# A change to a kernel

A Trainium2 kernel in Tile. Each change is traced through the code before it is run; then its result is given, and at the end why.

## The inputs

From the reference program:

~~~python
kernel_name = 'mk_macaron_d1_jaxref_r4_9d4e77'
~~~

The reference program's inputs, by name, type and shape:

~~~text
L0_attn_x: float32 [8, 512, 256]
L0_attn_weight: float32 [4096, 256]
L0_ffn_wqkv: float32 [2, 256, 1536]
L0_ffn_q_scale: float32 [2, 64]
L0_ffn_k_scale: float32 [2, 64]
L0_ffn_wo: float32 [2, 512, 256]
L0_ffn_ln_g: float32 [2, 256]
L0_ffn_ln_b: float32 [2, 256]
L0_ffn_w1: float32 [2, 256, 1364]
L0_ffn_b1: float32 [2, 1364]
L0_ffn_w2: float32 [2, 682, 256]
L0_ffn_b2: float32 [2, 256]
~~~

## The kernel

This version passes the check below.

~~~python
from contextlib import ExitStack
import concourse.bass as bass
import concourse.tile as tile
from concourse import mybir
from concourse.masks import make_identity
from concourse._compat import with_exitstack
F32 = mybir.dt.float32
AF = mybir.ActivationFunctionType
ALU = mybir.AluOpType
AX = mybir.AxisListType
PSUM = bass.MemoryType.PSUM
P = 128
B, N, D = 8, 512, 256
NT = N // P
DEPTH, HEADS, DH, WINDOW = 2, 8, 64, 128
INNER = HEADS * DH
NPAIR = HEADS // 2
HID = int(D * 4 * 2 / 3)
NHC = -(-HID // P)
LAST = HID - (NHC - 1) * P
QK_SCALE = 8.0
AH, AHD = 16, 16
NEG = -1.0e30
NVEC = 4 + 2 * NHC
@with_exitstack
def macaron(ctx: ExitStack, tc: tile.TileContext, x, weight, wqkv, wo, w1, w2, b2, vecs, qk_scales, rotary, out):
    nc = tc.nc
    const = ctx.enter_context(tc.tile_pool(name="const", bufs=1))
    xpool = ctx.enter_context(tc.tile_pool(name="xpool", bufs=1))
    wpool = ctx.enter_context(tc.tile_pool(name="wpool", bufs=1))
    small = ctx.enter_context(tc.tile_pool(name="small", bufs=4))
    ypool = ctx.enter_context(tc.tile_pool(name="ypool", bufs=4))
    zpool = ctx.enter_context(tc.tile_pool(name="zpool", bufs=4))
    ps1 = ctx.enter_context(tc.tile_pool(name="ps1", bufs=4, space=PSUM))
    ps2 = ctx.enter_context(tc.tile_pool(name="ps2", bufs=2, space=PSUM))
    xs = []
    for b in range(B):
        xs.append(xpool.tile([P, NT, D], F32, tag=f"x{b}", name=f"x{b}"))
    def load_x(b):
        nc.sync.dma_start(out=xs[b], in_=x[b].rearrange("(t p) c -> p t c", p=P))
    def load_weights(pool, l):
        wq = pool.tile([P, 2, 3 * INNER], F32, tag=f"wqkv{l}", name=f"wqkv{l}")
        for part in range(3):
            cols = slice(part * INNER, (part + 1) * INNER)
            nc.sync.dma_start(out=wq[:, :, cols], in_=wqkv[l, :, cols].rearrange("(k p) f -> p k f", p=P))
        o = pool.tile([P, NPAIR, D], F32, tag=f"wo{l}", name=f"wo{l}")
        nc.sync.dma_start(out=o, in_=wo[l].rearrange("(k p) f -> p k f", p=P))
        up = pool.tile([P, 2, 2 * HID], F32, tag=f"w1{l}", name=f"w1{l}")
        nc.sync.dma_start(out=up, in_=w1[l].rearrange("(k p) f -> p k f", p=P))
        down = pool.tile([P, NHC, D], F32, tag=f"w2{l}", name=f"w2{l}")
        nc.gpsimd.memset(down[:, NHC - 1, :], 0.0)
        full = (NHC - 1) * P
        nc.sync.dma_start(out=down[:, : NHC - 1, :], in_=w2[l, :full, :].rearrange("(k p) f -> p k f", p=P))
        nc.sync.dma_start(out=down[:LAST, NHC - 1, :], in_=w2[l, full:, :])
        nc.sync.dma_start(out=down[LAST : LAST + 1, NHC - 1, :], in_=b2[l : l + 1, :])
        return wq, o, up, down
    load_x(0)
    weights = [load_weights(wpool, 0), None]
    tabs, vec = [], []
    for l in range(DEPTH):
        tab = const.tile([P, NT, 2, 2, DH], F32, tag=f"tab{l}", name=f"tab{l}")
        nc.scalar.dma_start(out=tab.rearrange("p t a s d -> p (t a s d)"), in_=rotary)
        sc = const.tile([P, 2, 2, DH], F32, tag=f"scales{l}", name=f"scales{l}")
        nc.scalar.dma_start(out=sc.rearrange("p a s d -> p (a s d)"), in_=qk_scales[l : l + 1, :].partition_broadcast(P))
        ve = const.tile([P, NVEC], F32, tag=f"vec{l}", name=f"vec{l}")
        nc.scalar.dma_start(out=ve, in_=vecs[l])
        vec.append(ve)
        for t in range(NT):
            nc.gpsimd.tensor_mul(tab[:, t], tab[:, t], sc)
        tabs.append(tab)
    ident = const.tile([P, P], F32, tag="ident")
    make_identity(nc, ident)
    nhalf = const.tile([P, 2 * HEADS], F32, tag="nhalf")
    nc.gpsimd.memset(nhalf, -0.5)
    mask = const.tile([P, 2, P], F32, tag="mask")
    nc.gpsimd.memset(mask, 0.0)
    nc.gpsimd.affine_select(
        out=mask[:, 0, :], in_=mask[:, 0, :], compare_op=ALU.is_ge, fill=NEG, base=0, pattern=[[1, P]], channel_multiplier=-1
    )
    nc.gpsimd.affine_select(
        out=mask[:, 1, :], in_=mask[:, 1, :], compare_op=ALU.is_ge, fill=NEG, base=0, pattern=[[-1, P]], channel_multiplier=1
    )
    def layernorm_stats(halves):
        mv = small.tile([P, NT, 2], F32, tag="mv")
        for t, pieces in enumerate(halves):
            st = small.tile([P, len(pieces), 6], F32, tag="bnst")
            for i, piece in enumerate(pieces):
                nc.vector.bn_stats(st[:, i, :], piece)
            nc.vector.bn_aggr(mv[:, t, :], st.rearrange("p a b -> p (a b)"))
        ve = small.tile([P, NT], F32, tag="ve")
        nc.vector.tensor_scalar_add(ve, mv[:, :, 1], 1e-5)
        rstd = small.tile([P, NT], F32, tag="rstd")
        nc.gpsimd.tensor_tensor(rstd, ve, nhalf[:, :NT], ALU.pow)
        return mv, rstd
    def normalize(dst, src, mv, rstd, t):
        nc.vector.tensor_scalar(dst, src, mv[:, t, 0:1], rstd[:, t : t + 1], ALU.subtract, ALU.mult)
    def layernorm(src):
        mv, rstd = layernorm_stats([[src[:, t, :]] for t in range(NT)])
        y = ypool.tile([P, NT, D], F32, tag="y")
        for t in range(NT):
            normalize(y[:, t, :], src[:, t, :], mv, rstd, t)
        return y
    def transposed(src, c):
        pt = ps1.tile([P, NT, P], F32, tag="ps1")
        for t in range(NT):
            nc.tensor.transpose(pt[:, t, :], src[:, t, c * P : (c + 1) * P], ident)
        return pt.rearrange("p t q -> p (t q)")
    def shifted(src):
        z = zpool.tile([P, N + 1], F32, tag="z")
        nc.gpsimd.memset(z[:, 0:1], 0.0)
        nc.vector.tensor_copy(z[:, 1:], transposed(src, 1))
        return z
    def attention(work, y, l):
        wqkv_sb, wo_sb = weights[l][:2]
        z0 = zpool.tile([P, N + 1], F32, tag="z")
        nc.scalar.copy(z0[:, :N], transposed(y, 0))
        z1 = shifted(y)
        y1 = ypool.tile([P, NT, D], F32, tag="y")
        kT, v = [], []
        for t in range(NT):
            tok = slice(t * P, (t + 1) * P)
            qk = ps2.tile([P, 2, INNER], F32, tag="ps2")
            vp = ps1.tile([P, INNER], F32, tag="ps1")
            for part, dst in ((0, qk[:, 0, :]), (1, qk[:, 1, :]), (2, vp)):
                for c, z in ((0, z0), (1, z1)):
                    nc.tensor.matmul(
                        dst, lhsT=z[:, tok], rhs=wqkv_sb[:, c, part * INNER : (part + 1) * INNER], start=(c == 0), stop=(c == 1)
                    )
            vt = work.tile([P, INNER], F32, tag="v", bufs=3)
            nc.scalar.copy(vt, vp)
            v.append(vt)
            t2 = work.tile([P, 2, HEADS, 2, DH // 2], F32, tag="qk", bufs=4)
            nc.scalar.activation(t2.rearrange("p s h a d -> p (s h a d)"), qk.rearrange("p s f -> p (s f)"), AF.Square)
            ss = small.tile([P, 2 * HEADS], F32, tag="ss")
            nc.vector.reduce_sum(ss, t2.rearrange("p s h a d -> p (s h) (a d)"), axis=AX.X)
            nc.vector.tensor_scalar_max(ss, ss, 1e-24)
            rn = small.tile([P, 2 * HEADS], F32, tag="rn")
            nc.gpsimd.tensor_tensor(rn, ss, nhalf, ALU.pow)
            qn = work.tile([P, 2, HEADS, 2, DH // 2], F32, tag="qk", bufs=4)
            nc.vector.tensor_mul(
                qn.rearrange("p s h a d -> p (s h) (a d)"),
                qk.rearrange("p s (h d) -> p (s h) d", d=DH),
                rn.unsqueeze(2).to_broadcast([P, 2 * HEADS, DH]),
            )
            half = DH // 2
            tb = tabs[l][:, t]
            for a in range(2):
                nc.gpsimd.tensor_mul(
                    t2[:, :, :, a, :],
                    qn[:, :, :, 1 - a, :],
                    tb[:, 1, :, a * half : (a + 1) * half].unsqueeze(2).to_broadcast([P, 2, HEADS, half]),
                )
            qf, tf = (u.rearrange("p s h a d -> p s h (a d)") for u in (qn, t2))
            nc.vector.tensor_mul(qf, qf, tb[:, 0].unsqueeze(2).to_broadcast([P, 2, HEADS, DH]))
            nc.vector.tensor_add(qn, qn, t2)
            qT = work.tile([P, NPAIR, P], F32, tag="qT", bufs=2)
            kt = work.tile([P, NPAIR, P], F32, tag="kT", bufs=3)
            for s, dst in ((0, qT), (1, kt)):
                pt = ps1.tile([P, NPAIR, P], F32, tag="ps1")
                for pr in range(NPAIR):
                    nc.tensor.transpose(pt[:, pr, :], qn[:, s, 2 * pr : 2 * pr + 2].rearrange("p h a d -> p (h a d)"), ident)
                if s == 0:
                    nc.vector.tensor_copy(dst, pt)
                else:
                    nc.scalar.copy(dst, pt)
            kT.append(kt)
            blocks = [1] if t == 0 else [0, 1]
            lo, nk = blocks[0], len(blocks)
            oT = work.tile([P, NPAIR, P], F32, tag="oT", bufs=2)
            po = ps1.tile([P, NPAIR, P], F32, tag="ps1")
            for g in range(2):
                sp = ps2.tile([P, 2, 2, 2, P], F32, tag="ps2")
                for i in range(2):
                    for j in blocks:
                        for par in range(2):
                            rows = slice(par * DH, (par + 1) * DH)
                            nc.tensor.matmul(
                                sp[:, par, i, j, :],
                                lhsT=qT[rows, 2 * g + i, :],
                                rhs=kT[t - 1 + j][rows, 2 * g + i, :],
                                start=True,
                                stop=True,
                            )
                pr_ = work.tile([P, 4, nk, P], F32, tag="p", bufs=3)
                spv = sp.rearrange("p a i j k -> p (a i) j k")[:, :, lo:, :].rearrange("p h j k -> p h (j k)")
                prv = pr_.rearrange("p h j k -> p h (j k)")
                mk = mask[:, lo:, :].rearrange("p j k -> p (j k)").unsqueeze(1).to_broadcast([P, 4, nk * P])
                nc.vector.tensor_add(prv, spv, mk)
                nmax = small.tile([P, 4], F32, tag="nmax")
                nc.vector.tensor_reduce(nmax, prv, AX.X, ALU.max, negate=True)
                rs = small.tile([P, 4], F32, tag="rs")
                for h in range(4):
                    nc.scalar.activation(
                        prv[:, h, :], prv[:, h, :], AF.Exp, bias=nmax[:, h : h + 1], accum_out=rs[:, h : h + 1]
                    )
                ri = small.tile([P, 4], F32, tag="ri")
                nc.vector.reciprocal(ri, rs)
                nc.gpsimd.tensor_mul(prv, prv, ri.unsqueeze(2).to_broadcast([P, 4, nk * P]))
                pT = work.tile([P, 4, nk, P], F32, tag="pT", bufs=2)
                for a in range(2):
                    pt = ps1.tile([P, 2, nk, P], F32, tag="ps1")
                    for i in range(2):
                        for j in range(nk):
                            nc.tensor.transpose(pt[:, i, j, :], pr_[:, 2 * a + i, j, :], ident)
                    if a == 0:
                        nc.vector.tensor_copy(pT[:, 0:2], pt)
                    else:
                        nc.scalar.copy(pT[:, 2:4], pt)
                for i in range(2):
                    for par in range(2):
                        hd = 2 * (2 * g + i) + par
                        for j in range(nk):
                            nc.tensor.matmul(
                                po[par * DH : (par + 1) * DH, 2 * g + i, :],
                                lhsT=v[t - nk + 1 + j][:, hd * DH : (hd + 1) * DH],
                                rhs=pT[:, 2 * par + i, j, :],
                                start=(j == 0),
                                stop=(j == nk - 1),
                            )
            nc.scalar.copy(oT, po)
            py = ps1.tile([P, D], F32, tag="ps1")
            for pr in range(NPAIR):
                nc.tensor.matmul(py, lhsT=oT[:, pr, :], rhs=wo_sb[:, pr, :], start=(pr == 0), stop=(pr == NPAIR - 1))
            nc.vector.tensor_add(y1[:, t, :], py, y[:, t, :])
        return y1
    def glu(work, y1, l, xb, last):
        w1_sb, w2_sb = weights[l][2:]
        z = shifted(y1)
        sh = ps1.tile([P, NT, P], F32, tag="ps1")
        for t in range(NT):
            nc.tensor.transpose(sh[:, t, :], z[:, t * P : (t + 1) * P], ident)
        mv, rstd = layernorm_stats([[y1[:, t, :P], sh[:, t, :]] for t in range(NT)])
        hn = ypool.tile([P, NT, D], F32, tag="y")
        for t in range(NT):
            normalize(hn[:, t, :P], y1[:, t, :P], mv, rstd, t)
            normalize(hn[:, t, P:], sh[:, t, :], mv, rstd, t)
        hT = []
        for c in range(2):
            h = zpool.tile([P, N + 1], F32, tag="z")
            nc.vector.tensor_scalar(
                h[:, :N], transposed(hn, c), vec[l][:, c : c + 1], vec[l][:, 2 + c : 3 + c], ALU.mult, ALU.add
            )
            hT.append(h)
        us = []
        for m in range(NHC):
            n = P if m < NHC - 1 else LAST
            if m % 2 == 0:
                u2 = work.tile([P, 2, N], F32, tag="u", bufs=3)
                us.append(u2)
            u = us[-1][:, m % 2, :]
            if n < P:
                nc.gpsimd.memset(u, 1.0)
            ag = ps2.tile([P, 2, N], F32, tag="ps2")
            for s in (1, 0):
                for c in range(2):
                    at = s * HID + m * P
                    nc.tensor.matmul(
                        ag[:n, s, :], lhsT=w1_sb[:, c, at : at + n], rhs=hT[c][:, :N], start=(c == 0), stop=(c == 1)
                    )
            gl = work.tile([P, N], F32, tag="gl", bufs=2)
            bias = vec[l][:, 4:].rearrange("p (s m) -> p s m", s=2)
            nc.scalar.activation(gl[:n], ag[:n, 1, :], AF.Gelu, bias=bias[:n, 1, m : m + 1])
            nc.vector.scalar_tensor_tensor(u[:n], ag[:n, 0, :], bias[:n, 0, m : m + 1], gl[:n], ALU.add, ALU.mult)
        y2 = ypool.tile([P, NT, D], F32, tag="y")
        for t in range(NT):
            py = ps1.tile([P, D], F32, tag="ps1")
            for m in range(NHC):
                nc.tensor.matmul(
                    py,
                    lhsT=us[m // 2][:, m % 2, t * P : (t + 1) * P],
                    rhs=w2_sb[:, m, :],
                    start=(m == 0),
                    stop=(m == NHC - 1),
                )
            nc.vector.tensor_add(y2[:, t, :], py, y1[:, t, :])
            if last:
                nc.vector.scalar_tensor_tensor(xb[:, t, :], y2[:, t, :], 0.5, xb[:, t, :], ALU.mult, ALU.add)
        return y2
    def ffn(store):
        with tc.tile_pool(name="work", bufs=2) as work, tc.tile_pool(name="w_1", bufs=1) as w_1:
            weights[1] = load_weights(w_1, 1)
            for b in range(B):
                if not store and b + 1 < B:
                    load_x(b + 1)
                y = layernorm(xs[b])
                for l in range(DEPTH):
                    y1 = attention(work, y, l)
                    y = glu(work, y1, l, xs[b], l == DEPTH - 1)
                if store:
                    nc.sync.dma_start(out=out[b].rearrange("(t p) c -> p t c", p=P), in_=xs[b])
    def global_attention():
        with tc.tile_pool(name="gwork", bufs=2) as work, tc.tile_pool(name="gw", bufs=1) as gw:
            wa = []
            for hp in range(AH // 2):
                w = gw.tile([P, 2, 2, D], F32, tag=f"wa{hp}", name=f"wa{hp}")
                for c in range(2):
                    nc.sync.dma_start(
                        out=w[:, c],
                        in_=weight[hp * 2 * D : (hp + 1) * 2 * D, :].rearrange("(h c p) f -> c p h f", h=2, p=P)[c],
                    )
                wa.append(w)
            for b in range(B):
                y = layernorm(xs[b])
                zT = []
                for c in range(2):
                    z = zpool.tile([P, N + 1], F32, tag="z")
                    nc.vector.tensor_copy(z[:, :N], transposed(y, c))
                    zT.append(z)
                hT = work.tile([P, AH // 4, N], F32, tag="hT", bufs=2)
                for t in range(NT):
                    pad = work.tile([P, AH, 32], F32, tag="pad", bufs=2)
                    nc.gpsimd.memset(pad, 0.0)
                    nc.gpsimd.tensor_copy(pad[:, :, :AHD], y[:, t, :].rearrange("p (h d) -> p h d", d=AHD))
                    pt = ps1.tile([P, AH // 4, P], F32, tag="ps1")
                    for g in range(AH // 4):
                        nc.tensor.transpose(pt[:, g, :], pad[:, 4 * g : 4 * g + 4, :].rearrange("p h d -> p (h d)"), ident)
                    nc.scalar.copy(hT[:, :, t * P : (t + 1) * P], pt)
                for hp in range(AH // 2):
                    es, ris = [], []
                    rsum = small.tile([P, 2, NT], F32, tag="rsum")
                    for i in range(2):
                        e = work.tile([P, NT, N], F32, tag="e", bufs=4)
                        es.append(e)
                    for s in range(NT):
                        for i in range(2):
                            h = 2 * hp + i
                            rows = slice(32 * (h % 4), 32 * (h % 4) + AHD)
                            sp = ps1.tile([P, N], F32, tag="ps1")
                            nc.tensor.matmul(
                                sp, lhsT=hT[rows, h // 4, s * P : (s + 1) * P], rhs=hT[rows, h // 4, :], start=True, stop=True
                            )
                            nc.scalar.activation(
                                es[i][:, s, :], sp, AF.Exp, scale=1.0 / AHD**0.5, accum_out=rsum[:, i, s : s + 1]
                            )
                    rinv = small.tile([P, 2, NT], F32, tag="rinv")
                    nc.vector.reciprocal(rinv, rsum)
                    xw = work.tile([P, NT, 2, D], F32, tag="xw", bufs=2)
                    for s in range(NT):
                        pv = ps1.tile([P, 2 * D], F32, tag="ps1")
                        for c in range(2):
                            nc.tensor.matmul(
                                pv,
                                lhsT=zT[c][:, s * P : (s + 1) * P],
                                rhs=wa[hp][:, c].rearrange("p h f -> p (h f)"),
                                start=(c == 0),
                                stop=(c == 1),
                            )
                        nc.vector.tensor_copy(xw[:, s].rearrange("p h f -> p (h f)"), pv)
                    for i in range(2):
                        for t in range(NT):
                            pa = ps2.tile([P, D], F32, tag="ps2")
                            for s in range(NT):
                                nc.tensor.matmul(
                                    pa, lhsT=es[i][:, s, t * P : (t + 1) * P], rhs=xw[:, s, i, :], start=(s == 0), stop=(s == NT - 1)
                                )
                            nc.vector.scalar_tensor_tensor(
                                xs[b][:, t, :], pa, rinv[:, i, t : t + 1], xs[b][:, t, :], ALU.mult, ALU.add
                            )
    ffn(False)
    global_attention()
    ffn(True)
def _rotary():
    import numpy as np
    f32 = np.float32
    idx = np.arange(0, DH, 2, dtype=f32)
    inv_freq = (f32(1.0) / f32(10000.0) ** (idx / f32(DH))).astype(f32)
    t = np.arange(N, dtype=f32)
    freqs = (t[:, None] * inv_freq[None, :]).astype(f32)
    freqs = np.concatenate([freqs, freqs], axis=-1)
    base = ((idx + f32(0.4 * DH)) / f32(1.4 * DH)).astype(f32)
    power = ((t - f32(N // 2)) / f32(WINDOW // 2)).astype(f32)
    scale = (base[None, :] ** power[:, None]).astype(f32)
    scale = np.concatenate([scale, scale], axis=-1)
    cos, sin = np.cos(freqs), np.sin(freqs)
    sin = np.concatenate([-sin[:, : DH // 2], sin[:, DH // 2 :]], axis=-1)
    tab = np.stack([cos * scale * f32(QK_SCALE), cos / scale, sin * scale * f32(QK_SCALE), sin / scale], axis=1)
    return np.ascontiguousarray(tab.reshape(NT, P, 4 * DH).transpose(1, 0, 2).reshape(P, NT * 4 * DH).astype(f32))
def kernel(**inputs):
    import numpy as np
    import concourse.bacc as bacc
    from concourse.bass_utils import run_bass_kernel_spmd
    a = {k.replace("L0_ffn_", "").replace("L0_attn_", ""): np.ascontiguousarray(v) for k, v in inputs.items()}
    def by_partition(u):
        n = -(-u.shape[1] // P)
        u = np.pad(u, ((0, 0), (0, n * P - u.shape[1])))
        return u.reshape(DEPTH, n, P).transpose(0, 2, 1)
    vecs = np.concatenate([by_partition(u) for u in (a["ln_g"], a["ln_b"], a["b1"][:, :HID], a["b1"][:, HID:])], axis=2)
    qs, ks, half = a["q_scale"], a["k_scale"], DH // 2
    scales = np.concatenate([qs, ks, qs[:, half:], qs[:, :half], ks[:, half:], ks[:, :half]], axis=1)
    arrays = {
        "x": a["x"],
        "weight": a["weight"],
        "wqkv": a["wqkv"],
        "wo": a["wo"],
        "w1": a["w1"],
        "w2": a["w2"],
        "b2": a["b2"],
        "vecs": np.ascontiguousarray(vecs),
        "qk_scales": np.ascontiguousarray(scales),
        "rotary": _rotary(),
    }
    nc = bacc.Bacc("TRN2", target_bir_lowering=False, num_devices=1)
    feeds, args = {}, []
    for name, v in arrays.items():
        feeds[f"in_{name}_dram"] = v
        args.append(nc.dram_tensor(f"in_{name}_dram", v.shape, mybir.dt.from_np(v.dtype), kind="ExternalInput").ap())
    args.append(nc.dram_tensor("out_dram", a["x"].shape, F32, kind="ExternalOutput").ap())
    with tile.TileContext(nc) as tc:
        macaron(tc, *args)
    r = run_bass_kernel_spmd(nc, [feeds], core_ids=[0])
    return r.results[0]["out_dram"]
~~~

## The check

Each version is built for the chip and then run in the instruction-level simulator with its race detector on. The run must end, and the outputs must be finite and agree with the reference within bounds. A version can fail by a data race, a semaphore race, a deadlock, NaN or inf, wrong values, a read of memory that it has not written, or a refusal by the build. The simulator fills memory that was never written with NaN and refuses most reads of bytes that still belong to an earlier tile. Tile gives a tile its slot at its first write; tiles of one tag take their slots in the order in which the code first writes them, while other ready work may be reordered; a deadlock over slots is found when the kernel is built.

## Change 1, to the kernel above

~~~diff
--- before.py
+++ after.py
@@ -21,6 +21,7 @@
 QK_SCALE = 8.0
 AH, AHD = 16, 16
 NEG = -1.0e30
+LAG = 6
 NVEC = 4 + 2 * NHC
 @with_exitstack
 def macaron(ctx: ExitStack, tc: tile.TileContext, x, weight, wqkv, wo, w1, w2, b2, vecs, qk_scales, rotary, out):
@@ -29,8 +30,8 @@
     xpool = ctx.enter_context(tc.tile_pool(name="xpool", bufs=1))
     wpool = ctx.enter_context(tc.tile_pool(name="wpool", bufs=1))
     small = ctx.enter_context(tc.tile_pool(name="small", bufs=4))
-    ypool = ctx.enter_context(tc.tile_pool(name="ypool", bufs=4))
-    zpool = ctx.enter_context(tc.tile_pool(name="zpool", bufs=4))
+    ypool = ctx.enter_context(tc.tile_pool(name="ypool", bufs=2))
+    zpool = ctx.enter_context(tc.tile_pool(name="zpool", bufs=2))
     ps1 = ctx.enter_context(tc.tile_pool(name="ps1", bufs=4, space=PSUM))
     ps2 = ctx.enter_context(tc.tile_pool(name="ps2", bufs=2, space=PSUM))
     xs = []
@@ -55,12 +56,13 @@
         nc.sync.dma_start(out=down[LAST : LAST + 1, NHC - 1, :], in_=b2[l : l + 1, :])
         return wq, o, up, down
     load_x(0)
+    load_x(1)
     weights = [load_weights(wpool, 0), None]
     tabs, vec = [], []
     for l in range(DEPTH):
         tab = const.tile([P, NT, 2, 2, DH], F32, tag=f"tab{l}", name=f"tab{l}")
         nc.scalar.dma_start(out=tab.rearrange("p t a s d -> p (t a s d)"), in_=rotary)
-        sc = const.tile([P, 2, 2, DH], F32, tag=f"scales{l}", name=f"scales{l}")
+        sc = zpool.tile([P, 2, 2, DH], F32, tag=f"z{l}", name="sc")
         nc.scalar.dma_start(out=sc.rearrange("p a s d -> p (a s d)"), in_=qk_scales[l : l + 1, :].partition_broadcast(P))
         ve = const.tile([P, NVEC], F32, tag=f"vec{l}", name=f"vec{l}")
         nc.scalar.dma_start(out=ve, in_=vecs[l])
@@ -94,9 +96,9 @@
         return mv, rstd
     def normalize(dst, src, mv, rstd, t):
         nc.vector.tensor_scalar(dst, src, mv[:, t, 0:1], rstd[:, t : t + 1], ALU.subtract, ALU.mult)
-    def layernorm(src):
+    def layernorm(src, k=""):
         mv, rstd = layernorm_stats([[src[:, t, :]] for t in range(NT)])
-        y = ypool.tile([P, NT, D], F32, tag="y")
+        y = ypool.tile([P, NT, D], F32, tag=f"y{k}", name="y")
         for t in range(NT):
             normalize(y[:, t, :], src[:, t, :], mv, rstd, t)
         return y
@@ -105,19 +107,19 @@
         for t in range(NT):
             nc.tensor.transpose(pt[:, t, :], src[:, t, c * P : (c + 1) * P], ident)
         return pt.rearrange("p t q -> p (t q)")
-    def shifted(src):
-        z = zpool.tile([P, N + 1], F32, tag="z")
+    def shifted(src, k):
+        z = zpool.tile([P, N + 1], F32, tag=f"z{k}", name="z")
         nc.gpsimd.memset(z[:, 0:1], 0.0)
         nc.vector.tensor_copy(z[:, 1:], transposed(src, 1))
         return z
-    def attention(work, y, l):
+    def attention(work, k, y, l):
         wqkv_sb, wo_sb = weights[l][:2]
-        z0 = zpool.tile([P, N + 1], F32, tag="z")
+        z0 = zpool.tile([P, N + 1], F32, tag=f"z{k}", name="z0")
         nc.scalar.copy(z0[:, :N], transposed(y, 0))
-        z1 = shifted(y)
-        y1 = ypool.tile([P, NT, D], F32, tag="y")
-        kT, v = [], []
-        for t in range(NT):
+        z1 = shifted(y, k)
+        y1 = ypool.tile([P, NT, D], F32, tag=f"y{k}", name="y1")
+        kT, v = {}, {}
+        def front(t):
             tok = slice(t * P, (t + 1) * P)
             qk = ps2.tile([P, 2, INNER], F32, tag="ps2")
             vp = ps1.tile([P, INNER], F32, tag="ps1")
@@ -126,17 +128,17 @@
                     nc.tensor.matmul(
                         dst, lhsT=z[:, tok], rhs=wqkv_sb[:, c, part * INNER : (part + 1) * INNER], start=(c == 0), stop=(c == 1)
                     )
-            vt = work.tile([P, INNER], F32, tag="v", bufs=3)
+            vt = work.tile([P, INNER], F32, tag=f"v{k}", name="vt", bufs=3)
             nc.scalar.copy(vt, vp)
-            v.append(vt)
-            t2 = work.tile([P, 2, HEADS, 2, DH // 2], F32, tag="qk", bufs=4)
+            v[t] = vt
+            t2 = work.tile([P, 2, HEADS, 2, DH // 2], F32, tag="t2", bufs=1)
             nc.scalar.activation(t2.rearrange("p s h a d -> p (s h a d)"), qk.rearrange("p s f -> p (s f)"), AF.Square)
             ss = small.tile([P, 2 * HEADS], F32, tag="ss")
             nc.vector.reduce_sum(ss, t2.rearrange("p s h a d -> p (s h) (a d)"), axis=AX.X)
             nc.vector.tensor_scalar_max(ss, ss, 1e-24)
             rn = small.tile([P, 2 * HEADS], F32, tag="rn")
             nc.gpsimd.tensor_tensor(rn, ss, nhalf, ALU.pow)
-            qn = work.tile([P, 2, HEADS, 2, DH // 2], F32, tag="qk", bufs=4)
+            qn = work.tile([P, 2, HEADS, 2, DH // 2], F32, tag=f"qn{k}", name="qn", bufs=1)
             nc.vector.tensor_mul(
                 qn.rearrange("p s h a d -> p (s h) (a d)"),
                 qk.rearrange("p s (h d) -> p (s h) d", d=DH),
@@ -153,8 +155,10 @@
             qf, tf = (u.rearrange("p s h a d -> p s h (a d)") for u in (qn, t2))
             nc.vector.tensor_mul(qf, qf, tb[:, 0].unsqueeze(2).to_broadcast([P, 2, HEADS, DH]))
             nc.vector.tensor_add(qn, qn, t2)
-            qT = work.tile([P, NPAIR, P], F32, tag="qT", bufs=2)
-            kt = work.tile([P, NPAIR, P], F32, tag="kT", bufs=3)
+            return qn
+        def scores(t, qn):
+            qT = work.tile([P, NPAIR, P], F32, tag=f"qT{k}", name="qT", bufs=1)
+            kt = work.tile([P, NPAIR, P], F32, tag=f"kT{k}", name="kt", bufs=2)
             for s, dst in ((0, qT), (1, kt)):
                 pt = ps1.tile([P, NPAIR, P], F32, tag="ps1")
                 for pr in range(NPAIR):
@@ -163,11 +167,11 @@
                     nc.vector.tensor_copy(dst, pt)
                 else:
                     nc.scalar.copy(dst, pt)
-            kT.append(kt)
+            kT[t] = kt
             blocks = [1] if t == 0 else [0, 1]
             lo, nk = blocks[0], len(blocks)
-            oT = work.tile([P, NPAIR, P], F32, tag="oT", bufs=2)
-            po = ps1.tile([P, NPAIR, P], F32, tag="ps1")
+            probs = []
+            rsum = small.tile([P, HEADS], F32, tag="rs")
             for g in range(2):
                 sp = ps2.tile([P, 2, 2, 2, P], F32, tag="ps2")
                 for i in range(2):
@@ -181,62 +185,97 @@
                                 start=True,
                                 stop=True,
                             )
-                pr_ = work.tile([P, 4, nk, P], F32, tag="p", bufs=3)
+                pr_ = work.tile([P, 4, nk, P], F32, tag=f"p{k}", name="pr_", bufs=2)
                 spv = sp.rearrange("p a i j k -> p (a i) j k")[:, :, lo:, :].rearrange("p h j k -> p h (j k)")
                 prv = pr_.rearrange("p h j k -> p h (j k)")
                 mk = mask[:, lo:, :].rearrange("p j k -> p (j k)").unsqueeze(1).to_broadcast([P, 4, nk * P])
                 nc.vector.tensor_add(prv, spv, mk)
                 nmax = small.tile([P, 4], F32, tag="nmax")
                 nc.vector.tensor_reduce(nmax, prv, AX.X, ALU.max, negate=True)
-                rs = small.tile([P, 4], F32, tag="rs")
                 for h in range(4):
+                    hd = 4 * g + 2 * (h % 2) + h // 2
                     nc.scalar.activation(
-                        prv[:, h, :], prv[:, h, :], AF.Exp, bias=nmax[:, h : h + 1], accum_out=rs[:, h : h + 1]
+                        prv[:, h, :], prv[:, h, :], AF.Exp, bias=nmax[:, h : h + 1], accum_out=rsum[:, hd : hd + 1]
                     )
-                ri = small.tile([P, 4], F32, tag="ri")
-                nc.vector.reciprocal(ri, rs)
-                nc.gpsimd.tensor_mul(prv, prv, ri.unsqueeze(2).to_broadcast([P, 4, nk * P]))
-                pT = work.tile([P, 4, nk, P], F32, tag="pT", bufs=2)
-                for a in range(2):
+                probs.append(pr_)
+            return probs, rsum
+        def values(t, probs, rsum):
+            nk = min(t, 1) + 1
+            po = ps1.tile([P, HEADS, DH], F32, tag="ps1")
+            parts = [(g, par) for g in range(2) for par in range(2)]
+            turned = []
+            for n in range(len(parts) + 2):
+                if n < len(parts):
+                    g, par = parts[n]
                     pt = ps1.tile([P, 2, nk, P], F32, tag="ps1")
                     for i in range(2):
                         for j in range(nk):
-                            nc.tensor.transpose(pt[:, i, j, :], pr_[:, 2 * a + i, j, :], ident)
-                    if a == 0:
-                        nc.vector.tensor_copy(pT[:, 0:2], pt)
-                    else:
-                        nc.scalar.copy(pT[:, 2:4], pt)
-                for i in range(2):
-                    for par in range(2):
+                            nc.tensor.transpose(pt[:, i, j, :], probs[g][:, 2 * par + i, j, :], ident)
+                    pT = work.tile([P, 2, nk, P], F32, tag="pT", bufs=3)
+                    nc.scalar.copy(pT, pt)
+                    turned.append(pT)
+                if n >= 2:
+                    g, par = parts[n - 2]
+                    for i in range(2):
                         hd = 2 * (2 * g + i) + par
                         for j in range(nk):
                             nc.tensor.matmul(
-                                po[par * DH : (par + 1) * DH, 2 * g + i, :],
-                                lhsT=v[t - nk + 1 + j][:, hd * DH : (hd + 1) * DH],
-                                rhs=pT[:, 2 * par + i, j, :],
+                                po[:, hd, :],
+                                lhsT=turned[n - 2][:, i, j, :],
+                                rhs=v[t - nk + 1 + j][:, hd * DH : (hd + 1) * DH],
                                 start=(j == 0),
                                 stop=(j == nk - 1),
                             )
-            nc.scalar.copy(oT, po)
+            rinv = small.tile([P, HEADS], F32, tag="ri")
+            nc.vector.reciprocal(rinv, rsum)
+            o = work.tile([P, NPAIR, P], F32, tag="o", bufs=2)
+            nc.vector.tensor_mul(
+                o.rearrange("p a (h d) -> p (a h) d", d=DH), po, rinv.unsqueeze(2).to_broadcast([P, HEADS, DH])
+            )
+            return o
+        def turn(o):
+            pt = ps1.tile([P, NPAIR, P], F32, tag="ps1")
+            for pr in range(NPAIR):
+                nc.tensor.transpose(pt[:, pr, :], o[:, pr, :], ident)
+            nc.scalar.copy(o, pt)
+        def project(t, oT):
             py = ps1.tile([P, D], F32, tag="ps1")
             for pr in range(NPAIR):
                 nc.tensor.matmul(py, lhsT=oT[:, pr, :], rhs=wo_sb[:, pr, :], start=(pr == 0), stop=(pr == NPAIR - 1))
             nc.vector.tensor_add(y1[:, t, :], py, y[:, t, :])
+        qn = front(0)
+        yield
+        for t in range(NT):
+            if t > 0:
+                turn(o)
+            probs, rsum = scores(t, qn)
+            if t > 0:
+                project(t - 1, o)
+            yield
+            if t + 1 < NT:
+                qn = front(t + 1)
+                yield
+            o = values(t, probs, rsum)
+            yield
+        turn(o)
+        yield
+        project(NT - 1, o)
         return y1
-    def glu(work, y1, l, xb, last):
+    def glu(work, k, y1, l, xb, last):
         w1_sb, w2_sb = weights[l][2:]
-        z = shifted(y1)
+        z = shifted(y1, k)
         sh = ps1.tile([P, NT, P], F32, tag="ps1")
         for t in range(NT):
             nc.tensor.transpose(sh[:, t, :], z[:, t * P : (t + 1) * P], ident)
         mv, rstd = layernorm_stats([[y1[:, t, :P], sh[:, t, :]] for t in range(NT)])
-        hn = ypool.tile([P, NT, D], F32, tag="y")
+        hn = ypool.tile([P, NT, D], F32, tag=f"y{k}", name="hn")
         for t in range(NT):
             normalize(hn[:, t, :P], y1[:, t, :P], mv, rstd, t)
             normalize(hn[:, t, P:], sh[:, t, :], mv, rstd, t)
+        yield
         hT = []
         for c in range(2):
-            h = zpool.tile([P, N + 1], F32, tag="z")
+            h = zpool.tile([P, N + 1], F32, tag=f"z{k}", name="h")
             nc.vector.tensor_scalar(
                 h[:, :N], transposed(hn, c), vec[l][:, c : c + 1], vec[l][:, 2 + c : 3 + c], ALU.mult, ALU.add
             )
@@ -257,11 +296,12 @@
                     nc.tensor.matmul(
                         ag[:n, s, :], lhsT=w1_sb[:, c, at : at + n], rhs=hT[c][:, :N], start=(c == 0), stop=(c == 1)
                     )
-            gl = work.tile([P, N], F32, tag="gl", bufs=2)
             bias = vec[l][:, 4:].rearrange("p (s m) -> p s m", s=2)
-            nc.scalar.activation(gl[:n], ag[:n, 1, :], AF.Gelu, bias=bias[:n, 1, m : m + 1])
-            nc.vector.scalar_tensor_tensor(u[:n], ag[:n, 0, :], bias[:n, 0, m : m + 1], gl[:n], ALU.add, ALU.mult)
-        y2 = ypool.tile([P, NT, D], F32, tag="y")
+            nc.scalar.activation(u[:n], ag[:n, 1, :], AF.Gelu, bias=bias[:n, 1, m : m + 1])
+            nc.vector.scalar_tensor_tensor(u[:n], ag[:n, 0, :], bias[:n, 0, m : m + 1], u[:n], ALU.add, ALU.mult)
+            if m % 2 == 1:
+                yield
+        y2 = ypool.tile([P, NT, D], F32, tag=f"y{k}", name="y2")
         for t in range(NT):
             py = ps1.tile([P, D], F32, tag="ps1")
             for m in range(NHC):
@@ -275,19 +315,34 @@
             nc.vector.tensor_add(y2[:, t, :], py, y1[:, t, :])
             if last:
                 nc.vector.scalar_tensor_tensor(xb[:, t, :], y2[:, t, :], 0.5, xb[:, t, :], ALU.mult, ALU.add)
+            if t % 2 == 1:
+                yield
         return y2
     def ffn(store):
+        def stream(work, k, batches):
+            for b in batches:
+                y = layernorm(xs[b], k)
+                yield
+                for l in range(DEPTH):
+                    y1 = yield from attention(work, k, y, l)
+                    y = yield from glu(work, k, y1, l, xs[b], l == DEPTH - 1)
+                if store:
+                    nc.sync.dma_start(out=out[b].rearrange("(t p) c -> p t c", p=P), in_=xs[b])
         with tc.tile_pool(name="work", bufs=2) as work, tc.tile_pool(name="w_1", bufs=1) as w_1:
             weights[1] = load_weights(w_1, 1)
-            for b in range(B):
-                if not store and b + 1 < B:
-                    load_x(b + 1)
-                y = layernorm(xs[b])
-                for l in range(DEPTH):
-                    y1 = attention(work, y, l)
-                    y = glu(work, y1, l, xs[b], l == DEPTH - 1)
-                if store:
-                    nc.sync.dma_start(out=out[b].rearrange("(t p) c -> p t c", p=P), in_=xs[b])
+            if not store:
+                for b in range(2, B):
+                    load_x(b)
+            first, second = stream(work, 0, range(0, B, 2)), stream(work, 1, range(1, B, 2))
+            for _ in range(LAG):
+                next(first)
+            live = [second, first]
+            while live:
+                for s in list(live):
+                    try:
+                        next(s)
+                    except StopIteration:
+                        live.remove(s)
     def global_attention():
         with tc.tile_pool(name="gwork", bufs=2) as work, tc.tile_pool(name="gw", bufs=1) as gw:
             wa = []
@@ -300,10 +355,11 @@
                     )
                 wa.append(w)
             for b in range(B):
-                y = layernorm(xs[b])
+                k = b % 2
+                y = layernorm(xs[b], k)
                 zT = []
                 for c in range(2):
-                    z = zpool.tile([P, N + 1], F32, tag="z")
+                    z = zpool.tile([P, N + 1], F32, tag=f"z{k}", name="z")
                     nc.vector.tensor_copy(z[:, :N], transposed(y, c))
                     zT.append(z)
                 hT = work.tile([P, AH // 4, N], F32, tag="hT", bufs=2)
~~~

### Trace

1. Hunks in order.
 - `LAG = 6` is new.
 - `ypool` and `zpool` go from 4 to 2 slots, with tags now `y{k}` and `z{k}`, `k` being 0 or 1.
 - `load_x(1)` is issued early. `sc` moves from `const` to `zpool` tag `z{l}`.
 - `layernorm` and `shifted` take `k`.
 - `attention` becomes a generator with `front`, `scores`, `values`, `turn` and `project`. Its tags are `v{k}` 3, `t2` 1, `qn{k}` 1, `qT{k}` 1, `kT{k}` 2, `p{k}` 2, `pT` 3 and `o` 2.
 - Row sums become `rsum [P, HEADS]`. `po` becomes `[P, HEADS, DH]`, and normalisation follows the value matmul.
 - `glu` becomes a generator and Gelu writes `u` in place of `gl`.
 - `ffn` runs two streams over even and odd batches. `global_attention` uses `k = b % 2`.

2. SBUF space, bytes per partition, small tiles rounded to 32.
 - HID = 682, NHC = 6, LAST = 42, NVEC = 16.
 - const: 2·4096 + 2·64 + 512 + 64 + 1024 = 9920. xpool: 8·4096 = 32768.
 - One layer of weights: 12288 + 4096 + 10912 + 6144 = 33440, twice 66880.
 - ypool: 2·2·4096 = 16384. zpool: 2·2·2080 = 8320. small: 448·4 = 1792.
 - work: v 12288, t2 4096, qn 8192, qT 4096, kT 8192, p 16384, pT 6144, o 4096, u 12288, total 75776.
 - Sum: 211840. The Trainium skill's SBUF page gives about 208 KiB usable, so about 1,000 bytes remain. The old sum is 73728 for work plus 2048 for `scales`, again 211840, so the footprint did not grow.

3. PSUM: `ps1` has four one-bank slots and `ps2` two slots of two banks, 8 banks in all. New `po` is 8·64·4 = 2048 B, one bank. `pt [P, 2, nk, P]` is at most 2048 B. Both fit.

4. `sc` in `zpool`: tag `z0` holds 1024 B for l = 0 and `z1` for l = 1, inside slots sized for 2052 B. The last readers are the four `nc.gpsimd.tensor_mul(tab[:, t], tab[:, t], sc)`, all before any `z` tile is written. The slot is released and Tile orders the reuse.

5. Step counts per stream, one number per yield. 1 layernorm; 2 front0; 3 scores0; 4 front1; 5 values0; 6 scores1; 7 front2; 8 values1; 9 scores2; 10 front3; 11 values2; 12 scores3; 13 values3; 14 turn; 15 project3 plus `hn`; 16, 17, 18 the `u` pairs; 19, 20 `y2`. Layer 1 takes 21 to 39, and step 40 is the next layernorm.

6. Can the shared tag `u`, bufs 3, deadlock? One `glu` holds all three tiles from 16 to 20 and again from 35 to 39, with period 39. The first stream makes 6 steps, then `live = [second, first]`. So second's step s follows first's step s+5.
 - Second's step 16 comes after first's 21, and first's `u` tiles end at 20.
 - Second ends its own at step 20, before first's 26; first allocates again at 35.
 - Second's 35 to 39 come after first's 40 to 44, and first's next allocation is 55.
 - The middle batches repeat this with 39 added. In the last batch first stops and second goes on alone. At no point do both streams hold `u`.

7. Shared `o`, bufs 2: it is first written in `values(t)` and last read in `project(t)`, which is emitted before `values(t + 1)`. Each stream holds at most one. For t = 3 the order is values3, turn, project at step 15. Two slots suffice.

8. Shared `pT`, bufs 3: at n = 2 the third tile is written and `turned[0]` consumed. At n = 3 the fourth takes its slot. At n = 4 and 5 none is allocated. Nothing survives the yield.
 - `t2`, bufs 1, begins at Square and ends at `nc.vector.tensor_add(qn, qn, t2)`, inside one `front`.
 - `rs` in `small` is held from scores to values, at most two of 4.

9. Per-stream tags.
 - `qn{k}`: `front(t + 1)` follows `scores(t, qn)`, the last reader.
 - `v{k}`: at `front(t+1)`, v[t-1], v[t] and v[t+1] are live. v[t-2] was last read in `values(t-1)`, already emitted. That is exactly 3.
 - `kT{k}`: `scores(t)` needs t-1 and t. Tile t-2 ended with `scores(t-1)`, giving 2.
 - `p{k}`: two `probs`, consumed by `values(t)` before `scores(t+1)`.

10. `y{k}`, bufs 2: `y` and `y1` live in attention. `y` ends at project3, emitted before `hn`. `hn` ends with its transposes at step 16, before `y2` at 19. `y1` ends in the `y2` adds, before the next layer's `y1` at its project0.
 - `z{k}`: `z0` and `z1` end at front3. `z` ends with the `sh` transposes; then come `h` twice, last read at step 18. Two slots suffice.

11. ps1 and ps2 across yields: `qk`, `vp`, `sp`, `pt`, `po`, `sh`, `py` and `ag` each have their last reader in the step that writes them. In `values`, `po` plus one `pt` are live in code order. With per-tag first writes in code order, and a slot free at each of them as counted in steps 6 to 11, the code order itself is a feasible schedule, so no cycle is seen.

12. Head mapping. `sp[:, par, i]` becomes h = 2·par + i. The sum column is `4 * g + 2 * (h % 2) + h // 2` = 4g + 2i + par. `values` uses `hd = 2 * (2 * g + i) + par`, the same. For g = 1, h = 3, both give 7. All eight columns are written before `reciprocal`.

13. Value matmul: `turned[n - 2][:, i, j, :]` is [keys, queries] and `v[t - nk + 1 + j][:, hd * DH : ...]` is [keys, 64], so the output is [queries, 64]. t = 0 uses v[0] only; t = 3 uses v[2] and v[3].
 - Does a `start` wreck another head's sum in the bank? The PSUM page says first_mm clears bits, not data. Each head's j = 0 and j = 1 are adjacent, and finished heads receive no further matmul. Both j operands come ready together, `pT` by one copy and `v` from earlier fronts. TensorE matmuls complete in program order, and nothing in the code opens two groups at once.

14. `o` is written as head hd at columns 64·hd through `p a (h d) -> p (a h) d`, a mergeable view of [P, 8, 64] matching `po`. The multiply has one PSUM input, which is legal for VectorE. `turn` reads all four slices of `o` by transpose into `pt`, then `nc.scalar.copy(o, pt)` overwrites it. The copy depends on all four transposes, so the write cannot pass a read. Row p of pair pr is inner index 128·pr + p, matching `wo` loaded as `(k p) f`.

15. Deferred normalisation: row sums are at least about 1 because the row maximum is subtracted. Dividing after the matmul is the same algebra, with nothing infinite.

16. Gelu in place: `activation(u[:n], ...)` writes, then `scalar_tensor_tensor(u[:n], ag..., u[:n])` reads and rewrites the same elements. At m = 5 `memset(u, 1.0)` precedes both, leaving row 42 at 1.0 for `b2` and later rows against zero weights.

17. Inputs and names: x0 and x1 load at the top, x2 to x7 before the streams start. `weights[1]` is set before any `next`. `k` is never rebound in the generators, and `return y1` / `return y2` pass through `yield from`. In `global_attention` each batch uses one `y{k}` and two `z{k}`, within 2.

18. Weighing: no fault was found. The riskiest access is the shared `u` with three slots, closed by `LAG = 6` putting second's step 16 after first's step 20. Next is the in-place `nc.scalar.copy(o, pt)`, closed by its data dependence. The forecast is a pass, with residual risk in the narrow SBUF margin, which equals the old one.

Verdict before the run: it passes the check (chance of passing: 91 in 100).

### Result

The version passed the check.

## Why change 1 passed

A near version deadlocked:

~~~text
DeadlockException: Deadlock detected!
Tile u2_1405 (needed by I-1411, InstActivation from kernel.py::290) is waiting for a slot of tag 'u' of pool 'work' (bufs=3); all of that tag's slots are held by u2_1346, u2_1375, u2_1390.
Tile ag_1421 (needed by I-1422, InstMatmult from kernel.py::286) is waiting for a slot of tag 'ps2' of pool 'ps2' (bufs=2); all of that tag's slots are held by ag_1406, ag_1413.
Tile py_1486 (needed by I-1487, InstMatmult from kernel.py::298) is waiting for a slot of tag 'ps1' of pool 'ps1' (bufs=4); all of that tag's slots are held by py_1453, py_1461, py_1470, py_1478.
[cut]
~~~

From that version to this one (the hunks that bear on the fault; 2 others are left out):

~~~diff
--- before.py
+++ after.py
@@ -22,5 +22,5 @@
 AH, AHD = 16, 16
 NEG = -1.0e30
-LAG = 1
+LAG = 6
 NVEC = 4 + 2 * NHC
 @with_exitstack
@@ -243,12 +247,18 @@
         yield
         for t in range(NT):
+            if t > 0:
+                turn(o)
             probs, rsum = scores(t, qn)
+            if t > 0:
+                project(t - 1, o)
             yield
             if t + 1 < NT:
                 qn = front(t + 1)
                 yield
-            po = values(t, probs)
+            o = values(t, probs, rsum)
             yield
-            project(t, po, rsum)
+        turn(o)
+        yield
+        project(NT - 1, o)
         return y1
     def glu(work, k, y1, l, xb, last):
~~~

The easiest place to break is `u2 = work.tile([P, 2, N], F32, tag="u", bufs=3)`. Both streams share its three slots, and one `glu` keeps all three until its last `y2` matmul. `LAG = 6` keeps the holdings apart: second's step s follows first's step s+5. First holds `u` in steps 16 to 20, and second's own 16 to 20 fall after first's 21 to 25. Layer 1 uses 35 to 39, and first's next batch starts allocating at 55.

The near version had `LAG = 1`, so second's step s followed first's step s. It had no separate yield after `turn(o)`, so its `u` pairs fell at 15, 16 and 17. First takes one slot, second one, first another, and second then needs a fourth. That fits the message: `u2_1405` waits while `u2_1346`, `u2_1375` and `u2_1390` hold the tag. The message names no stream, so the split two to first and one to second is likely. Neither `glu` can finish, since each lacks a third tile. The `ps2` and `ps1` waits on `ag_1421` and `py_1486` likely follow from this.

The rule comes from the code plus Tile's stated slot order: tiles of one tag are first written in code order. The near version gave no program, so nothing reached a chip. The new order with `LAG = 1` is not run.

The trace in hindsight. The forecast was right. Step 6 decided it, resting on the yield count in step 5; both recount exactly, with 19 steps per layer and 39 per batch. The totals of step 2 also recount: 75776 for work, 211840 overall, about 1,000 left, and 211840 for the old kernel. Step 11 argues feasibility from code order, and step 13 relies on the two j matmuls of a head staying together; neither rests on a left-out line. The result settles the slot doubts of steps 6 to 11, and that the layout fits. It settles nothing about a chip.

To carry over. When two interleaved generators share a pool tag whose slots one of them holds in full across yields, number the yields of each and check that the lag keeps the holding intervals disjoint in every layer and batch.
